# A change to a kernel

A Trainium2 kernel in Tile. Each change is traced through the code before it is run; then its result is given, and at the end why.

## The reference

~~~python
import numpy as np
import jax
import jax.numpy as jnp
def _softmax(x, axis=-1):
    return jax.nn.softmax(x, axis=axis)
def _gelu(x):
    return jax.nn.gelu(x, approximate=True)
def _silu(x):
    return jax.nn.silu(x)
def _sigmoid(x):
    return jax.nn.sigmoid(x)
def _layernorm(x, axis=-1, eps=1e-05):
    m = jnp.mean(x, axis=axis, keepdims=True)
    v = jnp.var(x, axis=axis, keepdims=True)
    return (x - m) / jnp.sqrt(v + eps)
def _scatter_add(tgt, idx, src, axis=0):
    return tgt.at[idx].add(src)
def _segment_sum(src, seg, n):
    return jax.ops.segment_sum(src, seg, n)
kernel_name = 'mk_seq_preln_d1_jaxref_r4_332231'
def setup_inputs(seed: int=0):
    np.random.seed(seed)
    _w = jnp.asarray
    def _L0_attn_setup():
        import jax, jax.numpy as jnp
        import numpy as np
        B, S, QD = (2, 1024, 512)
        H, D = (32, 64)
        INNER = H * D
        key = jax.random.key(seed)
        ks = jax.random.split(key, 6)
        scale = 1.0 / np.sqrt(QD)
        return {'hidden_states': jax.random.normal(ks[0], (B, S, QD), dtype=jnp.float32), 'Wq': jax.random.normal(ks[1], (QD, INNER), dtype=jnp.float32) * scale, 'Wk': jax.random.normal(ks[2], (QD, INNER), dtype=jnp.float32) * scale, 'Wv': jax.random.normal(ks[3], (QD, INNER), dtype=jnp.float32) * scale, 'Wo': jax.random.normal(ks[4], (INNER, QD), dtype=jnp.float32) * (1.0 / np.sqrt(INNER)), 'bo': jax.random.normal(ks[5], (QD,), dtype=jnp.float32) * 0.01}
    _L0_attn_in = _L0_attn_setup()
    def _L0_ffn_setup():
        import jax, jax.numpy as jnp
        import numpy as np
        E, TOP_K, D, H = (8, 2, 512, 352)
        B, S = (2, 512)
        key = jax.random.key(seed)
        ks = jax.random.split(key, 8)
        x = jax.random.normal(ks[0], (B, S, D), dtype=jnp.float32)
        gate_w = jax.random.normal(ks[1], (E, D), dtype=jnp.float32) * (1.0 / np.sqrt(D))
        gate_b = jax.random.normal(ks[2], (E,), dtype=jnp.float32) * 0.01
        bias = jnp.zeros((E,), dtype=jnp.float32)
        w1 = jax.random.normal(ks[3], (E, H, D), dtype=jnp.float32) * (1.0 / np.sqrt(D))
        b1 = jax.random.normal(ks[4], (E, H), dtype=jnp.float32) * 0.01
        w2 = jax.random.normal(ks[5], (E, D, H), dtype=jnp.float32) * (1.0 / np.sqrt(H))
        b2 = jax.random.normal(ks[6], (E, D), dtype=jnp.float32) * 0.01
        return {'x': x, 'gate_w': gate_w, 'gate_b': gate_b, 'bias': bias, 'w1': w1, 'b1': b1, 'w2': w2, 'b2': b2}
    _L0_ffn_in = _L0_ffn_setup()
    _d = {'L0_attn_hidden_states': _L0_attn_in['hidden_states'], 'L0_attn_Wq': _L0_attn_in['Wq'], 'L0_attn_Wk': _L0_attn_in['Wk'], 'L0_attn_Wv': _L0_attn_in['Wv'], 'L0_attn_Wo': _L0_attn_in['Wo'], 'L0_attn_bo': _L0_attn_in['bo'], 'L0_ffn_gate_w': _L0_ffn_in['gate_w'], 'L0_ffn_gate_b': _L0_ffn_in['gate_b'], 'L0_ffn_bias': _L0_ffn_in['bias'], 'L0_ffn_w1': _L0_ffn_in['w1'], 'L0_ffn_b1': _L0_ffn_in['b1'], 'L0_ffn_w2': _L0_ffn_in['w2'], 'L0_ffn_b2': _L0_ffn_in['b2']}
    _x0 = _d['L0_attn_hidden_states']
    _d['L0_attn_hidden_states'] = jax.random.normal(jax.random.fold_in(jax.random.key(seed), 1), (1, 2048, 512), dtype=_x0.dtype)
    del _x0
    return _d
def reference(L0_attn_hidden_states, L0_attn_Wq, L0_attn_Wk, L0_attn_Wv, L0_attn_Wo, L0_attn_bo, L0_ffn_gate_w, L0_ffn_gate_b, L0_ffn_bias, L0_ffn_w1, L0_ffn_b1, L0_ffn_w2, L0_ffn_b2):
    def _L0_attn_ref(hidden_states, Wq, Wk, Wv, Wo, bo):
        import jax, jax.numpy as jnp
        import numpy as np
        B, S, QD = (2, 1024, 512)
        H, D = (32, 64)
        INNER = H * D
        b, s, _ = hidden_states.shape
        def proj(W):
            return (hidden_states @ W).reshape(b, s, H, D).transpose(0, 2, 1, 3)
        q = jax.nn.relu(proj(Wq))
        k = jax.nn.relu(proj(Wk))
        v = proj(Wv)
        kv = jnp.einsum('bhsd,bhse->bhde', k, v)
        qkv = jnp.einsum('bhsd,bhde->bhse', q, kv)
        key_sum = k.sum(axis=2)
        normalizer = jnp.einsum('bhsd,bhd->bhs', q, key_sum)
        normalizer = jnp.clip(normalizer, 1e-06, None)[..., None]
        out = qkv / normalizer
        out = out.transpose(0, 2, 1, 3).reshape(b, s, INNER)
        return out @ Wo + bo
    def _L0_ffn_ref(x, gate_w, gate_b, bias, w1, b1, w2, b2):
        import jax, jax.numpy as jnp
        import numpy as np
        E, TOP_K, D, H = (8, 2, 512, 352)
        B, S = (2, 512)
        b, s, d = x.shape
        xf = x.reshape(-1, d)
        scores = xf @ gate_w.T + gate_b + bias
        top_scores, top_idx = jax.lax.top_k(scores, TOP_K)
        gates = jax.nn.softmax(top_scores, axis=-1)
        comb = jnp.sum(jax.nn.one_hot(top_idx, E, dtype=gates.dtype) * gates[..., None], axis=1)
        h = jax.nn.silu(jnp.einsum('td,ehd->teh', xf, w1) + b1)
        y = jnp.einsum('teh,edh->ted', h, w2) + b2
        out = jnp.einsum('ted,te->td', y, comb)
        return out.reshape(b, s, d)
    x = L0_attn_hidden_states
    x = x + _L0_attn_ref(_layernorm(x, axis=-1), L0_attn_Wq, L0_attn_Wk, L0_attn_Wv, L0_attn_Wo, L0_attn_bo)
    x = x + _L0_ffn_ref(_layernorm(x, axis=-1), L0_ffn_gate_w, L0_ffn_gate_b, L0_ffn_bias, L0_ffn_w1, L0_ffn_b1, L0_ffn_w2, L0_ffn_b2)
    return x
_drawn_inputs = setup_inputs
def setup_inputs(seed=0):
    import zlib
    import numpy as np
    out = dict(_drawn_inputs(seed))
    spreads = {'L0_ffn_bias': (0.0, 0.1)}
    factors = {'L0_ffn_b1': 8.0, 'L0_ffn_b2': 8.0}
    for name, (base, spread) in spreads.items():
        noise = np.random.default_rng([zlib.crc32(name.encode()), seed]).standard_normal(out[name].shape)
        drawn = base * np.exp(spread * noise) if base else spread * noise
        out[name] = jnp.asarray(drawn.astype(out[name].dtype))
    for name, factor in factors.items():
        out[name] = (out[name] * factor).astype(out[name].dtype)
    return out
~~~

## The kernel

This version passes the check below.

~~~python
from contextlib import ExitStack
import concourse.bass as bass
import concourse.tile as tile
from concourse import mybir
from concourse.bass import ds, ts
from concourse.masks import make_identity
from concourse._compat import with_exitstack
FP = mybir.dt.float32
FR = mybir.dt.float32r
BF = mybir.dt.bfloat16
I32 = mybir.dt.int32
U32 = mybir.dt.uint32
AF = mybir.ActivationFunctionType
ALU = mybir.AluOpType
AX = mybir.AxisListType
PSUM = bass.MemoryType.PSUM
DRAM = bass.MemoryType.DRAM
P = 128
N_TRASH = P
@with_exitstack
def linear_attention__then__moe_kernel(
    ctx: ExitStack,
    tc: tile.TileContext,
    x: bass.AP,
    wq: bass.AP,
    wk: bass.AP,
    wv: bass.AP,
    wo: bass.AP,
    bo: bass.AP,
    gate_w: bass.AP,
    gate_b: bass.AP,
    bias: bass.AP,
    w1: bass.AP,
    b1: bass.AP,
    w2: bass.AP,
    b2: bass.AP,
    out: bass.AP,
):
    nc = tc.nc
    S, C = x.shape
    INNER = wq.shape[1]
    E, HF = b1.shape
    D = 64
    CC = C // P
    NT = S // P
    TB = 512
    TT = TB // P
    NB = S // TB
    QW = 512
    NQ = INNER // QW
    PP = QW // P
    HQ = QW // D
    NH = -(-HF // P)
    HL = HF - (NH - 1) * P
    NTT = 2 * NT + E - 1
    J = NT
    EPS = 1e-5
    F1B = 3
    G1 = 8
    F1 = -(-(2 * G1 * P - E * (P - 1)) // P) // 2 * 2
    assert E * J == P
    const = ctx.enter_context(tc.tile_pool(name="const", bufs=1))
    fp1 = ctx.enter_context(tc.tile_pool(name="fp1", bufs=1))
    dram = ctx.enter_context(tc.tile_pool(name="dram", bufs=1, space=DRAM))
    ps = ctx.enter_context(tc.tile_pool(name="ps", bufs=2, space=PSUM))
    KB = 256
    W1N = E * CC * HF
    W2N = E * NH * C
    AREA = 2 * W1N + W2N
    area = const.tile([P, AREA], FR, name="area")
    def region(kb, n):
        return area[:, kb * KB : kb * KB + n]
    xT = [
        region(k0, 16 * KB).rearrange("p (l c s) -> p l c s", l=2, c=CC) for k0 in (0, 16, 32, 88)
    ]
    slot_s = [
        region(k0, 16 * KB).rearrange("p (c l n) -> p c l n", c=CC, l=2) for k0 in (48, 104)
    ]
    slot_n = [
        region(k0, 16 * KB).rearrange("p (c l n) -> p c l n", c=CC, l=2) for k0 in (64, 120)
    ]
    kvt = region(80, 4 * KB).rearrange("p (l a b) -> p l a b", l=2, a=PP)
    stage = region(84, 4 * KB).rearrange("p (l n) -> p l n", l=2)
    wos = [region(k0, 4 * KB).rearrange("p (l n) -> p l n", l=2) for k0 in (80, 84)]
    w1a = [
        area[:, l * W1N : (l + 1) * W1N].rearrange("p (e c h) -> p e c h", e=E, c=CC)
        for l in range(2)
    ]
    w1f = [area[:, l * W1N : (l + 1) * W1N] for l in range(2)]
    w2h = area[:, 2 * W1N :].rearrange("p (e k n) -> p e k n", e=E, k=NH)
    xnd = dram.tile([NT, P, 2, C], FR, name="xnd")
    kvd = dram.tile([NQ, P, 2, PP, P], FR, name="kvd")
    x1d = dram.tile([NT, P, C], FP, name="x1d")
    w1d = dram.tile([2, P, W1N], FR, name="w1d")
    xg_d = dram.tile([S, C + E], FP, name="xg_d")
    xg_1 = dram.tile([G1 * P, C + E], FP, name="xg_1")
    hd = dram.tile([F1, P, HF], FP, name="hd")
    def acc_bank(name):
        return ps.tile([P, 512], FP, tag="acc", bufs=4, name=name)
    def mm_bank(name):
        return ps.tile([P, 512], FP, tag="mm", bufs=2, name=name)
    def aux_bank(name):
        return ps.tile([P, 512], FP, tag="aux", bufs=2, name=name)
    def mm3(o, lhs, rhs, start, stop):
        (lh, ll), (rh, rl) = lhs, rhs
        nc.tensor.matmul(o, lh, rh, start=start, stop=False)
        nc.tensor.matmul(o, lh, rl, start=False, stop=False)
        nc.tensor.matmul(o, ll, rh, start=False, stop=stop)
    def split(hi, lo, src):
        nc.scalar.copy(hi, src)
        nc.vector.tensor_sub(lo, src, hi.bitcast(FP))
    def words(engine, o, i):
        engine.dma_start(o.bitcast(FP), i.bitcast(FP))
    ident = const.tile([P, P], FP, name="ident")
    make_identity(nc, ident)
    eps = const.tile([P, 1], FP, name="eps")
    nc.vector.memset(eps, EPS)
    nc.scalar.activation(const.tile([P, 1], FP, tag="sd", bufs=2, name="sd"), eps, AF.Sqrt)
    rc = ctx.enter_context(tc.tile_pool(name="rc", bufs=1))
    frp = ctx.enter_context(tc.tile_pool(name="frp", bufs=1))
    attn = ExitStack()
    fpb = attn.enter_context(tc.tile_pool(name="fpb", bufs=1))
    frw = attn.enter_context(tc.tile_pool(name="frw", bufs=1))
    xs = {}
    def load_x(t):
        xs[t] = fpb.tile([P, C], FP, tag="x", bufs=3, name="xt")
        nc.sync.dma_start(xs[t], x[ts(t, P), :])
    raws = {}
    def raw_load(key, src):
        raws[key] = fpb.tile([P, 512], FP, tag="raw", bufs=4, name="raw")
        nc.sync.dma_start(raws[key], src)
    def raw_split(key, hi, lo):
        split(hi, lo, raws.pop(key))
    load_x(0)
    for c in range(CC):
        raw_load(("k", 0, c), wk[ts(c, P), ts(0, QW)])
    load_x(1)
    def norm(xt, dst, on_act=False):
        st = const.tile([P, 6], FP, tag="st", bufs=2, name="st")
        nc.vector.bn_stats(st, xt)
        mv = const.tile([P, 2], FP, tag="mv", bufs=2, name="mv")
        nc.vector.bn_aggr(mv, st)
        sd = const.tile([P, 1], FP, tag="sd", bufs=2, name="sd")
        nc.scalar.activation(sd, mv[:, 1:2], AF.Sqrt, bias=eps)
        rs = const.tile([P, 1], FP, tag="rs", bufs=2, name="rs")
        nc.vector.reciprocal(rs, sd)
        if on_act:
            mr = const.tile([P, 1], FP, tag="mr", bufs=2, name="mr")
            nc.vector.tensor_scalar(mr, mv[:, 0:1], rs, -1.0, ALU.mult, ALU.mult)
            nc.scalar.activation(dst, xt, AF.Identity, bias=mr, scale=rs)
        else:
            nc.vector.tensor_scalar(dst, xt, mv[:, 0:1], rs, ALU.subtract, ALU.mult)
    def transpose4(src, name):
        tp = aux_bank(name)
        tp3 = tp.rearrange("p (c s) -> p c s", c=4)
        for c in range(4):
            nc.tensor.transpose(tp3[:, c, :], src[:, ts(c, P)], ident)
        return tp3
    xns, gacc, kts, kacc = {}, {}, {}, {}
    def a_norm(t):
        xn = fpb.tile([P, C], FP, tag="xn", bufs=3, name="xn")
        norm(xs.pop(t), xn)
        xns[t] = frw.tile([P, 2, C], FR, tag="xs", bufs=3, name="xn_hl")
        split(xns[t][:, 0, :], xns[t][:, 1, :], xn)
        words(nc.sync, xnd[t], xns[t])
        tp3 = transpose4(xn, "xtp")
        b, tt = divmod(t, TT)
        split(xT[b][:, 0, :, ts(tt, P)], xT[b][:, 1, :, ts(tt, P)], tp3)
    def a_xn(s):
        xns[s] = frw.tile([P, 2, C], FR, tag="xs", bufs=3, name="xn_hl")
        words(nc.sync, xns[s], xnd[s % NT])
    def xt_parts(t, c):
        b, tt = divmod(t, TT)
        return xT[b][:, 0, c, ts(tt, P)], xT[b][:, 1, c, ts(tt, P)]
    def parts(slot, c):
        return slot[:, c, 0, :], slot[:, c, 1, :]
    def a_k(s):
        j, t = divmod(s, NT)
        pk = mm_bank("pk")
        for c in range(CC):
            mm3(pk, xt_parts(t, c), parts(slot_s[j % 2], c), c == 0, c == CC - 1)
        k = frp.tile([P, 2, QW], FR, tag="kk", bufs=2, name="k")
        nc.scalar.activation(k[:, 0, :], pk, AF.Relu)
        nc.vector.scalar_tensor_tensor(
            k[:, 1, :], pk, 0.0, k[:, 0, :].bitcast(FP), ALU.max, ALU.subtract
        )
        kts[s] = k
        if t == 0:
            kacc[j] = fpb.tile([P, QW], FP, tag="kacc", bufs=2, name="kacc")
            nc.vector.tensor_scalar_max(kacc[j], pk, 0.0)
        else:
            nc.vector.scalar_tensor_tensor(kacc[j], pk, 0.0, kacc[j], ALU.max, ALU.add)
    def a_g(s):
        j, t = divmod(s, NT)
        if t == 0:
            gacc[j] = [acc_bank(f"g{c}") for c in range(CC)]
        k, xn = kts.pop(s), xns.pop(s)
        for c in range(CC):
            mm3(
                gacc[j][c], (xn[:, 0, ts(c, P)], xn[:, 1, ts(c, P)]), (k[:, 0, :], k[:, 1, :]),
                t == 0, t == NT - 1,
            )
        if t == NT - 1:
            for c in range(CC):
                split(slot_n[1][:, c, 0, :], slot_n[1][:, c, 1, :], gacc[j][c])
    ksb = {}
    def a_kv(j):
        pkv = aux_bank("pkv").rearrange("p (a b) -> p a b", a=PP)
        for p in range(PP):
            for c in range(CC):
                w, g = slot_n[0][:, c], slot_n[1][:, c]
                mm3(
                    pkv[:, p, :], (w[:, 0, ts(p, P)], w[:, 1, ts(p, P)]),
                    (g[:, 0, ts(p, P)], g[:, 1, ts(p, P)]), c == 0, c == CC - 1,
                )
        for r in range(0, P, D):
            o = slice(r, r + D)
            split(kvt[o, 0, :, o], kvt[o, 1, :, o], pkv[o, :, o])
        words(nc.sync, kvd[j], kvt)
        pks = aux_bank("pks")
        nc.tensor.matmul(pks, ones, kacc[j], start=True, stop=True)
        ksb[j] = fpb.tile([P, QW], FP, tag="ksb", bufs=NQ, name="ksb")
        nc.scalar.copy(ksb[j], pks)
    qs, qTs, x1s, xn2s, x2Ts, ms = {}, {}, {}, {}, {}, {}
    def b_x1(s):
        j, t = divmod(s, NT)
        x1s[s] = fpb.tile([P, C], FP, tag="x1", bufs=4, name="x1")
        if j == 0:
            nc.sync.dma_start(x1s[s], x[ts(t, P), :])
            nc.gpsimd.tensor_add(x1s[s], x1s[s], bo_b)
        else:
            nc.sync.dma_start(x1s[s], x1d[t])
    def b_q(s):
        j, t = divmod(s, NT)
        pq = mm_bank("pq")
        for c in range(CC):
            mm3(pq, xt_parts(t, c), parts(slot_s[j % 2], c), c == 0, c == CC - 1)
        q = fpb.tile([P, QW], FP, tag="x", bufs=3, name="q")
        nc.scalar.activation(q, pq, AF.Relu)
        qs[s] = q
    def b_n(s):
        j, t = divmod(s, NT)
        q = qs[s]
        q3 = q.rearrange("p (h d) -> p h d", h=HQ)
        qk = fpb.tile([P, QW], FP, tag="kacc", bufs=2, name="qk")
        (nc.gpsimd if j == NQ - 1 else nc.vector).tensor_mul(qk, q, ksb[j])
        n = rc.tile([P, HQ, 1], FP, tag="n", bufs=2, name="n")
        nc.vector.tensor_reduce(n, qk.rearrange("p (h d) -> p h d", h=HQ), AX.X, ALU.add)
        nc.vector.tensor_scalar_max(n, n, 1e-6)
        nc.vector.reciprocal(n, n)
        qn = fpb.tile([P, QW], FP, tag="xn", bufs=3, name="qn")
        nc.vector.tensor_tensor(
            qn.rearrange("p (h d) -> p h d", h=HQ), q3, n.to_broadcast([P, HQ, D]), ALU.mult
        )
        qs[s] = qn
    def b_t(s):
        tp3 = transpose4(qs.pop(s), "qtp")
        qT = frw.tile([P, 2, PP, P], FR, tag="xs", bufs=3, name="qT")
        split(qT[:, 0], qT[:, 1], tp3)
        qTs[s] = qT
    def b_m(j, p):
        if p == 0:
            ms[j] = frp.tile([P, 2, PP, P], FR, tag="kk", bufs=2, name="kv_sb")
            words(nc.sync, ms[j], kvd[j])
        kv, w = ms[j], wos[p % 2]
        raw_split(("o", j, p), w[:, 0, :], w[:, 1, :])
        pm = aux_bank("pm")
        mm3(pm, (kv[:, 0, p, :], kv[:, 1, p, :]), (w[:, 0, :], w[:, 1, :]), True, True)
        m = slot_n[j % 2][:, p]
        split(m[:, 0, :], m[:, 1, :], pm)
    def b_o(s):
        j, t = divmod(s, NT)
        po = acc_bank("po")
        qT = qTs.pop(s)
        for p in range(PP):
            mm3(po, (qT[:, 0, p, :], qT[:, 1, p, :]), parts(slot_n[j % 2], p), p == 0, p == PP - 1)
        x1 = x1s[s]
        nc.vector.tensor_add(x1, x1, po)
        if j < NQ - 1:
            nc.sync.dma_start(x1d[t], x1s.pop(s))
        else:
            nc.sync.dma_start(out[ts(t, P), :], x1)
            xn2 = fp1.tile([P, C], FP, tag="f1", bufs=F1B, name="xn2")
            norm(x1s.pop(s), xn2, on_act=True)
            nc.sync.dma_start(xg_d[ts(t, P), 0:C], xn2)
            if t < G1:
                nc.sync.dma_start(xg_1[ts(t, P), 0:C], xn2)
            xn2s[t] = xn2
    def b_t2(t):
        tp3 = transpose4(xn2s.pop(t), "x2tp")
        x2T = frp.tile([P, CC, P], FP, tag="kk", bufs=2, name="x2T")
        nc.scalar.copy(x2T, tp3)
        x2Ts[t] = x2T
    route, mks = {}, {}
    def b_s(t):
        x2T = x2Ts.pop(t)
        pg = acc_bank("pg")
        for c in range(CC):
            nc.tensor.matmul(pg[:, 0:E], x2T[:, c, :], gw[:, c, :], start=c == 0, stop=c == CC - 1)
        sc = rc.tile([P, E], FP, tag="sc", bufs=2, name="sc")
        nc.vector.tensor_add(sc, pg[:, 0:E], gsum)
        top = rc.tile([P, 8], FP, tag="top", bufs=2, name="top")
        nc.vector.max(top, sc)
        at = rc.tile([P, 8], U32, tag="at", bufs=2, name="at")
        nc.vector.max_index(at, top, sc)
        ef = rc.tile([P, 2, 1], FP, tag="ef", bufs=3, name="ef")
        nc.vector.tensor_copy(ef[:, :, 0], at[:, 0:2])
        mk = rc.tile([P, 2, E], BF, tag="mk", bufs=TT + 2, name="mk")
        nc.vector.tensor_tensor(
            mk, iota8.to_broadcast([P, 2, E]), ef.to_broadcast([P, 2, E]), ALU.is_equal
        )
        nc.vector.tensor_sub(dif[:, t : t + 1], top[:, 0:1], top[:, 1:2])
        m = rc.tile([P, E], BF, tag="m", bufs=2, name="m")
        nc.vector.tensor_add(m, mk[:, 0, :], mk[:, 1, :])
        route[t], mks[t] = (ef, m), mk
    def b_r(t):
        ef, m = route[t]
        mk = mks[t]
        pr = acc_bank("pr")
        nc.tensor.matmul(pr[:, 0:E], upper, m, start=True, stop=False)
        nc.tensor.matmul(pr[:, 0:E], ones_bf, macc, start=False, stop=True)
        nc.vector.tensor_add(macc, macc, m)
        mr = rc.tile([P, 2, E], FP, tag="mr", bufs=2, name="mr")
        nc.vector.tensor_tensor(
            mr, mk, pr[:, 0:E].rearrange("p (a e) -> p a e", a=1).to_broadcast([P, 2, E]), ALU.mult
        )
        rk = rc.tile([P, 2, 1], FP, tag="rk", bufs=2, name="rk")
        nc.vector.tensor_reduce(rk, mr, AX.X, ALU.add)
        jf = rc.tile([P, 2, 1], FP, tag="jf", bufs=2, name="jf")
        nc.vector.tensor_scalar(jf, rk, 1.0 / P, -(P - 1) / (2.0 * P), ALU.mult, ALU.add)
        nc.vector.tensor_scalar(jf, jf, 12582912.0, 12582912.0, ALU.add, ALU.subtract)
        pos = rc.tile([P, 2, 1], FP, tag="pos", bufs=2, name="pos")
        nc.vector.scalar_tensor_tensor(pos, jf, -float(P), rk, ALU.mult, ALU.add)
        ej = rc.tile([P, 2, 1], FP, tag="ej", bufs=2, name="ej")
        nc.vector.scalar_tensor_tensor(ej, ef, float(J), jf, ALU.mult, ALU.add)
        oh = frp.tile([P, 2, 2, P], FR, tag="hT", bufs=2, name="oh")
        for n in range(2):
            nc.gpsimd.tensor_scalar(oh[:, n, 0, :], iota, ej[:, n, :], None, ALU.is_equal)
            nc.gpsimd.tensor_scalar(
                oh[:, n, 1, :], iota, pos[:, n, :], tok1[:, t : t + 1], ALU.is_equal, ALU.mult
            )
        route[t] = oh
    tabs = {}
    ptab = {}
    def b_tab(t):
        g, first, last = (0, 0, G1 - 1) if t < G1 else (1, G1, NT - 1)
        if t == first:
            ptab[g] = acc_bank("ptab")
        oh = route.pop(t)
        for n in range(2):
            nc.tensor.matmul(
                ptab[g][:, 0:P], oh[:, n, 0, :], oh[:, n, 1, :],
                start=(t == first and n == 0), stop=(t == last and n == 1),
            )
        if t == last:
            tabs[g] = rc.tile([P, P], FR, name=f"tab{g}")
            nc.scalar.copy(tabs[g], ptab.pop(g)[:, 0:P])
    def b_gates(b):
        g = rc.tile([P, 2, TT], FP, tag="g", bufs=2, name="g")
        for n in range(2):
            nc.scalar.activation(g[:, n, :], dif[:, ts(b, TT)], AF.Sigmoid, scale=1.0 - 2.0 * n)
        for tt in range(TT):
            t = b * TT + tt
            mk = mks[t]
            cb = rc.tile([P, E], FP, tag="cb", bufs=2, name="cb")
            nc.vector.tensor_scalar(cb, mk[:, 0, :], g[:, 0, tt : tt + 1], None, ALU.mult)
            nc.vector.scalar_tensor_tensor(
                cb, mk[:, 1, :], g[:, 1, tt : tt + 1], cb, ALU.mult, ALU.add
            )
            nc.sync.dma_start(xg_d[ts(t, P), C : C + E], cb)
            if t < G1:
                nc.sync.dma_start(xg_1[ts(t, P), C : C + E], cb)
    ones = fpb.tile([P, P], FP, name="ones")
    nc.gpsimd.memset(ones, 1.0)
    ones_bf = rc.tile([P, P], BF, name="ones_bf")
    nc.gpsimd.memset(ones_bf, 1.0)
    upper = rc.tile([P, P], BF, name="upper")
    nc.gpsimd.affine_select(
        out=upper, in_=ones_bf, compare_op=ALU.is_gt, fill=0.0, base=0, pattern=[[1, P]],
        channel_multiplier=-1,
    )
    def temp():
        return fp1.tile([P, C + E], FP, tag="f1", bufs=F1B, name="temp")
    def iota_fp(name, shape, pattern, base, mult, dt=FP):
        ti = temp()[:, 0 : shape[1]].bitcast(I32)
        nc.gpsimd.iota(ti, pattern=pattern, base=base, channel_multiplier=mult)
        tf = rc.tile(shape, dt, name=name)
        nc.gpsimd.tensor_copy(tf, ti)
        return tf
    iota = iota_fp("iota", [P, P], [[1, P]], 0, 0, BF)
    iota8 = iota[:, 0:E].rearrange("p (a e) -> p a e", a=1)
    tok1 = iota_fp("tok1", [P, NT], [[P, NT]], 1, 1)
    part = iota_fp("part", [P, 1], [[0, 1]], 0, 1)
    e_of = rc.tile([P, 1], FP, name="e_of")
    nc.vector.tensor_scalar(e_of, part, 1.0 / J, -(J - 1) / (2.0 * J), ALU.mult, ALU.add)
    nc.vector.tensor_scalar(e_of, e_of, 12582912.0, 12582912.0, ALU.add, ALU.subtract)
    j_of = rc.tile([P, 1], FP, name="j_of")
    nc.vector.scalar_tensor_tensor(j_of, e_of, -float(J), part, ALU.mult, ALU.add)
    j128 = rc.tile([P, 1], FP, name="j128")
    nc.vector.tensor_scalar_mul(j128, j_of, float(P))
    j128f = rc.tile([P, 1], FP, name="j128f")
    nc.vector.tensor_scalar_add(j128f, j128, float(P - 1))
    trow = rc.tile([P, 1], FP, name="trow")
    nc.vector.tensor_scalar_add(trow, part, float(S + 1))
    j01 = const.tile([P, 2], FP, name="j01")
    for n in range(2):
        nc.vector.tensor_scalar(j01[:, n : n + 1], j_of, float(n), None, ALU.is_equal)
    e_bf = rc.tile([P, 1], BF, name="e_bf")
    nc.vector.tensor_copy(e_bf, e_of)
    same = rc.tile([P, E], FP, name="same")
    nc.vector.tensor_scalar(same, iota[:, 0:E], e_of, None, ALU.is_equal)
    pick = rc.tile([P, E, J], BF, name="pick")
    nc.vector.memset(pick, 0.0)
    nc.vector.tensor_copy(
        pick[:, :, 0:2], same.rearrange("p (e a) -> p e a", a=1).to_broadcast([P, E, 2])
    )
    macc = rc.tile([P, E], BF, name="macc")
    nc.vector.memset(macc, 0.0)
    dif = rc.tile([P, NT], FP, name="dif")
    gb = temp()[:, 0 : 2 * E].rearrange("p (l e) -> p l e", l=2)
    nc.gpsimd.dma_start(gb[:, 0, :], gate_b.partition_broadcast(P))
    nc.gpsimd.dma_start(gb[:, 1, :], bias.partition_broadcast(P))
    gsum = const.tile([P, E], FP, name="gsum")
    nc.gpsimd.tensor_add(gsum, gb[:, 0, :], gb[:, 1, :])
    gw = rc.tile([P, CC, E], FP, name="gw")
    nc.gpsimd.dma_start(gw, gate_w.rearrange("(c p) e -> p c e", p=P))
    bo_b = fpb.tile([P, C], FP, name="bo_b")
    nc.gpsimd.dma_start(bo_b, bo.partition_broadcast(P))
    b1m = const.tile([P, HF], FR, name="b1m")
    b1r = temp()[:, 0:HF]
    for e in range(E):
        nc.gpsimd.dma_start(b1r[e * J : (e + 1) * J, :], b1[e].partition_broadcast(J))
    b1h = temp()[:, 0:HF]
    nc.gpsimd.tensor_copy(b1m, b1r)
    nc.gpsimd.tensor_copy(b1h, b1m.bitcast(FP))
    nc.gpsimd.tensor_sub(b1r, b1r, b1h)
    nc.gpsimd.tensor_scalar(b1h, b1h, j01[:, 0:1], None, ALU.mult)
    nc.gpsimd.tensor_scalar(b1r, b1r, j01[:, 1:2], None, ALU.mult)
    nc.gpsimd.tensor_add(b1m, b1h, b1r)
    nc.gpsimd.memset(area[:, 80 * KB : 84 * KB].bitcast(FP), 0.0)
    trash = temp()[:, 0:C]
    nc.gpsimd.memset(trash, 0.0)
    nc.gpsimd.dma_start(out[S : S + N_TRASH, :], trash)
    for c in range(CC):
        raw_split(("k", 0, c), slot_s[0][:, c, 0, :], slot_s[0][:, c, 1, :])
    a_norm(0)
    n_w1 = W1N // 512
    for s in range(NQ * NT):
        j, t = divmod(s, NT)
        if j == 0:
            if t + 2 < NT:
                load_x(t + 2)
            if t + 1 < NT:
                a_norm(t + 1)
        if s + 1 >= NT and s + 1 < NQ * NT:
            a_xn(s + 1)
        if t == 8 and j + 1 < NQ:
            for c in range(CC):
                raw_load(("k", j + 1, c), wk[ts(c, P), ts(j + 1, QW)])
        if t in (9, 10, 11, 12) and j + 1 < NQ:
            c = t - 9
            w = slot_s[(j + 1) % 2]
            raw_split(("k", j + 1, c), w[:, c, 0, :], w[:, c, 1, :])
        if t == 9 and j == NQ - 1:
            for c in range(CC):
                raw_load(("q", 0, c), wq[ts(c, P), ts(0, QW)])
        if t in (10, 11, 12, 13) and j == NQ - 1:
            c = t - 10
            raw_split(("q", 0, c), slot_s[0][:, c, 0, :], slot_s[0][:, c, 1, :])
        if t == 12:
            for c in range(CC):
                raw_load(("v", j, c), wv[ts(c, P), ts(j, QW)])
        if t in (13, 14):
            for c in (2 * t - 26, 2 * t - 25):
                raw_split(("v", j, c), slot_n[0][:, c, 0, :], slot_n[0][:, c, 1, :])
        w = s - NT
        if 0 <= w < n_w1:
            if w == 0:
                raw_load(("w1", 0), w1[:, ts(0, 512)])
            raw_split(("w1", w), stage[:, 0, :], stage[:, 1, :])
            for l in range(2):
                words(nc.sync, w1d[l][:, ts(w, 512)], stage[:, l, :])
            if w + 1 < n_w1:
                raw_load(("w1", w + 1), w1[:, ts(w + 1, 512)])
        a_k(s)
        if s:
            a_g(s - 1)
        if j and t == 2:
            a_kv(j - 1)
    b_x1(0)
    b_x1(1)
    a_g(NQ * NT - 1)
    def load_o(j, p):
        raw_load(("o", j, p), wo[j * QW + p * P : j * QW + (p + 1) * P, :])
    def load_w1(l, e):
        n = CC * HF
        words(nc.gpsimd, w1f[l][:, e * n : (e + 1) * n], w1d[l][:, e * n : (e + 1) * n])
    def tail(s):
        t2 = s - (NQ - 1) * NT
        for lag, f in ((3, b_t2), (4, b_s), (5, b_r), (6, b_tab)):
            if 0 <= t2 - lag < NT:
                f(t2 - lag)
                if f is b_s and (t2 - lag) % TT == TT - 1:
                    b_gates((t2 - lag) // TT)
    NI = NTT + NTT % 2
    idx = const.tile([P, 2, NI], I32, name="idx")
    eid = const.tile([1, NI], I32, name="eid")
    sel2 = const.tile([P, NI, 1], FR, name="sel2")
    emask = const.tile([P, NI, E], BF, name="emask")
    taken = rc.tile([P, 1], FP, name="taken")
    def assign(g):
        i0, i1 = ((0, F1), (F1, NI))[g]
        n = i1 - i0
        wide = rc.tile([P, E, J], BF, tag="wide", bufs=1, name="wide")
        nc.vector.tensor_copy(
            wide, macc.rearrange("p (e a) -> p e a", a=1).to_broadcast([P, E, J])
        )
        pn = acc_bank("pn")
        nc.tensor.matmul(
            pn[:, 0:1], wide.rearrange("p e j -> p (e j)"), ones_bf[:, 0:1], start=True, stop=True
        )
        used = rc.tile([P, 1], FP, tag="used", bufs=2, name="used")
        if g == 0:
            nc.vector.tensor_tensor(used, pn[:, 0:1], j128f, ALU.is_gt)
        else:
            nc.vector.tensor_tensor(used, pn[:, 0:1], j128, ALU.is_gt)
            nc.vector.tensor_sub(used, used, taken)
        pi = acc_bank("pi")
        used_bf = rc.tile([P, 1], BF, tag="used_bf", bufs=2, name="used_bf")
        nc.vector.tensor_copy(used_bf, used)
        nc.tensor.matmul(pi[:, 0:1], upper, used_bf, start=True, stop=True)
        nth = rc.tile([P, 1], FP, tag="nth", bufs=2, name="nth")
        nc.vector.tensor_copy(nth, pi[:, 0:1])
        sel = rc.tile([P, NI], FR, tag="sel", bufs=1, name="sel")[:, 0:n]
        nc.vector.tensor_scalar(sel, iota[:, 0:n], nth, used, ALU.is_equal, ALU.mult)
        sel_bf = rc.tile([P, NI], BF, tag="sel_bf", bufs=1, name="sel_bf")[:, 0:n]
        nc.vector.tensor_scalar(sel_bf, iota[:, 0:n], nth, used, ALU.is_equal, ALU.mult)
        if g == 0:
            nc.vector.tensor_scalar(taken, nth, float(F1), used, ALU.is_lt, ALU.mult)
        pt = acc_bank("pt")
        for k in range(g + 1):
            nc.tensor.matmul(pt[:, 0:n], tabs[k], sel, start=k == 0, stop=k == g)
        nc.vector.tensor_scalar(idx[:, 0, i0:i1], pt[:, 0:n], 1.0, 0.0, ALU.subtract, ALU.max)
        pad = rc.tile([P, NI], FP, tag="pad", bufs=1, name="pad")[:, 0:n]
        nc.vector.tensor_scalar(pad, pt[:, 0:n], 0.0, trow, ALU.is_equal, ALU.mult)
        nc.vector.scalar_tensor_tensor(
            idx[:, 1, i0:i1], pt[:, 0:n], -1.0, pad, ALU.add, ALU.add
        )
        pe = acc_bank("pe")
        nc.tensor.matmul(pe[0:1, 0:n], e_bf, sel_bf, start=True, stop=True)
        nc.vector.tensor_copy(eid[:, i0:i1], pe[0:1, 0:n])
        po2 = mm_bank("po2")
        nc.tensor.matmul(
            po2[:, 0:n], pick.rearrange("p e j -> p (e j)"), sel_bf, start=True, stop=True
        )
        nc.scalar.copy(sel2[:, i0:i1, 0], po2[:, 0:n])
        sele = rc.tile([P, NI, E], BF, tag="sele", bufs=1, name="sele")[:, 0:n]
        nc.vector.tensor_tensor(
            sele, sel_bf.rearrange("p (i a) -> p i a", a=1).to_broadcast([P, n, E]),
            same.rearrange("p (a e) -> p a e", a=1).to_broadcast([P, n, E]), ALU.mult,
        )
        pm = mm_bank("pm")
        nc.tensor.matmul(
            pm[:, 0 : n * E], ones_bf, sele.rearrange("p i e -> p (i e)"), start=True, stop=True
        )
        nc.scalar.copy(emask[:, i0:i1].rearrange("p i e -> p (i e)"), pm[:, 0 : n * E])
    NS = NQ * NT
    for s in range(NS + 2):
        j, t = divmod(s, NT)
        if s + 2 < NS:
            b_x1(s + 2)
        if s < NS:
            b_q(s)
            b_n(s)
        if s == 0:
            for p in range(PP):
                load_o(0, p)
        if s == 1:
            a_kv(NQ - 1)
            for p in range(PP):
                b_m(0, p)
        if 2 <= s < NS + 2:
            b_o(s - 2)
        if 1 <= s < NS + 1:
            b_t(s - 1)
        if j < NQ - 1:
            if t == 4:
                for c in range(CC):
                    raw_load(("q", j + 1, c), wq[ts(c, P), ts(j + 1, QW)])
            if t in (5, 6, 7, 8):
                c = t - 5
                w = slot_s[(j + 1) % 2]
                raw_split(("q", j + 1, c), w[:, c, 0, :], w[:, c, 1, :])
            if t == 9:
                for p in range(PP):
                    load_o(j + 1, p)
            if t in (10, 11, 12, 13):
                b_m(j + 1, t - 10)
        tail(s)
        if s == (NQ - 1) * NT + G1 - 1 + 6:
            assign(0)
        for l, e, t0 in (
            (0, 0, 5), (0, 1, 5), (1, 1, 6), (1, 2, 6), (1, 3, 7), (1, 4, 7), (1, 5, 8), (1, 6, 8),
            (1, 7, 9), (0, 2, 9), (0, 3, 10), (0, 4, 10), (0, 5, 13), (0, 6, 13), (0, 7, 14), (1, 0, 14),
        ):
            if s == (NQ - 1) * NT + t0:
                load_w1(l, e)
    attn.close()
    cw = ctx.enter_context(tc.tile_pool(name="cw", bufs=1, reuse_waits="tile"))
    w2l = cw.tile([P, E, NH, C], FR, name="w2l")
    raw2 = {}
    def load_w2(e, k):
        n = P if k < NH - 1 else HL
        raw2[e, k] = cw.tile([P, C], FP, tag="y", bufs=2, name="raw2")
        nc.sync.dma_start(raw2[e, k][:n, :], w2[e, k * P : k * P + n, :])
        if k == NH - 1:
            nc.sync.dma_start(raw2[e, k][n : n + 1, :], b2[e : e + 1, :])
    def split_w2(e, k):
        n = P if k < NH - 1 else HL + 1
        split(w2h[:n, e, k, :], w2l[:n, e, k, :], raw2.pop((e, k))[:n, :])
    pieces = [(e, k) for e in range(E) for k in range(NH)]
    def prep_w2(n):
        for i in range(n):
            if pieces:
                load_w2(*pieces[0])
                split_w2(*pieces.pop(0))
    HB = 2
    hbuf = cw.tile([P, HB, NH * P], FP, name="hbuf")
    nc.vector.memset(hbuf[:, :, HF:], 0.0)
    nc.vector.memset(hbuf[:, :, HF : HF + 1], 1.0)
    gates = const.tile([P, NI], FP, name="gates")
    xgs, xgTs, hTs, hslot = {}, {}, {}, {}
    n_h = 0
    def c_e(i):
        return ds(
            nc.values_load(
                eid[0:1, i : i + 1], engines=[mybir.EngineType.PE], min_val=0, max_val=E - 1,
                skip_runtime_bounds_check_because="it is the number of one of the E experts, or 0",
            ),
            1,
        )
    def c_x(i):
        xg = fp1.tile([P, C + E], FP, tag="f1", bufs=F1B, name="xg")
        rows = xg_1 if i < F1 else xg_d
        nc.gpsimd.indirect_dma_start(
            xg, None, rows[:, :], bass.IndirectOffsetOnAxis(idx[:, 0, i : i + 1].bitcast(U32), 0)
        )
        xgs[i] = xg
    def c_t(i):
        xg = xgs.pop(i)
        tp3 = transpose4(xg, "xgtp")
        xgT = frp.tile([P, 2, CC, P], FR, tag="kk", bufs=2, name="xgT")
        split(xgT[:, 0], xgT[:, 1], tp3)
        xgTs[i] = xgT
        ge = const.tile([P, E], FP, tag="ge", bufs=2, name="ge")
        nc.vector.tensor_mul(ge, xg[:, C : C + E], emask[:, i, :])
        nc.vector.tensor_reduce(gates[:, i : i + 1], ge, AX.X, ALU.add)
    def h_slot(i):
        nonlocal n_h
        hslot[i] = hbuf[:, n_h % HB, :]
        n_h += 1
        return hslot[i]
    def c_h(i):
        e = c_e(i)
        xgT = xgTs.pop(i)
        ph = mm_bank("ph")
        for c in range(CC):
            mm3(
                ph[:, 0:HF], (xgT[:, 0, c, :], xgT[:, 1, c, :]), (w1a[0][:, e, c, :], w1a[1][:, e, c, :]),
                c == 0, False,
            )
        nc.tensor.matmul(
            ph[:, 0:HF], sel2[:, i, :].to_broadcast([P, P]), b1m, start=False, stop=True
        )
        nc.scalar.activation(h_slot(i)[:, 0:HF], ph[:, 0:HF], AF.Silu)
    def h_out(i):
        nc.sync.dma_start(hd[i], hslot.pop(i)[:, 0:HF])
    def h_in(i):
        nc.sync.dma_start(h_slot(i)[:, 0:HF], hd[i])
    def c_ht(i):
        h = hslot.pop(i)
        tp = aux_bank("htp").rearrange("p (k s) -> p k s", k=4)
        for k in range(NH):
            nc.tensor.transpose(tp[:, k, :], h[:, ts(k, P)], ident)
        hT = frp.tile([P, 2, NH, P], FR, tag="hT", bufs=2, name="hT")
        split(hT[:, 0], hT[:, 1], tp[:, 0:NH, :])
        hTs[i] = hT
    def c_y(i):
        e = c_e(i)
        hT = hTs.pop(i)
        py = acc_bank("py")
        for k in range(NH):
            n = P if k < NH - 1 else HL + 1
            mm3(
                py, (hT[:n, 0, k, :], hT[:n, 1, k, :]), (w2h[:n, e, k, :], w2l[:n, e, k, :]),
                k == 0, k == NH - 1,
            )
        ys = cw.tile([P, C], FP, tag="y", bufs=2, name="ys")
        nc.vector.tensor_scalar(ys, py, gates[:, i : i + 1], None, ALU.mult)
        nc.gpsimd.indirect_dma_start(
            out[:, :], bass.IndirectOffsetOnAxis(idx[:, 1, i : i + 1].bitcast(U32), 0), ys, None,
            compute_op=ALU.add,
        )
    c_x(0)
    c_x(1)
    c_t(0)
    for i in range(F1):
        if i % 2 == 0 and NS + 2 + i // 2 < NS + 6:
            tail(NS + 2 + i // 2)
        if i == F1 - 1:
            assign(1)
        c_h(i)
        h_out(i)
        if i + 1 < F1:
            c_t(i + 1)
        if i + 2 < F1:
            c_x(i + 2)
        prep_w2(3)
    prep_w2(len(pieces))
    lead = 3
    for i in range(lead):
        h_in(i)
        c_ht(i)
        if i == 0:
            c_x(F1)
            c_x(F1 + 1)
        c_y(i)
    c_t(F1)
    late = lead
    for i in range(F1, NTT + 1):
        if i < NTT:
            c_h(i)
        if i + 1 < NTT:
            c_t(i + 1)
        if i + 2 < NTT:
            c_x(i + 2)
        if i > F1:
            c_y(i - 1)
        if i % 2 == 0 and late < F1:
            h_in(late)
            c_ht(late)
            c_y(late)
            late += 1
        if i < NTT:
            c_ht(i)
_SHAPE = (1, 2048, 512)
def kernel(**inputs):
    import numpy as np
    import concourse.bacc as bacc
    from concourse.bass_utils import run_bass_kernel_spmd
    a = {n: np.asarray(v) for n, v in inputs.items()}
    x = a["L0_attn_hidden_states"]
    w1 = a["L0_ffn_w1"]
    e, h, d = w1.shape
    given = {
        "x": x.reshape(x.shape[0] * x.shape[1], x.shape[2]),
        "wq": a["L0_attn_Wq"],
        "wk": a["L0_attn_Wk"],
        "wv": a["L0_attn_Wv"],
        "wo": a["L0_attn_Wo"],
        "bo": a["L0_attn_bo"],
        "gate_w": a["L0_ffn_gate_w"].T,
        "gate_b": a["L0_ffn_gate_b"],
        "bias": a["L0_ffn_bias"],
        "w1": w1.reshape(e, h, d // P, P).transpose(3, 0, 2, 1).reshape(P, -1),
        "b1": a["L0_ffn_b1"],
        "w2": a["L0_ffn_w2"].transpose(0, 2, 1),
        "b2": a["L0_ffn_b2"],
    }
    nc = bacc.Bacc(
        "TRN2", target_bir_lowering=False, num_devices=1, dynamic_dma_scratch_size=2048
    )
    arrays, args = {}, []
    for name, v in given.items():
        v = np.ascontiguousarray(v)
        arrays[f"in_{name}"] = v
        args.append(
            nc.dram_tensor(f"in_{name}", v.shape, mybir.dt.from_np(v.dtype), kind="ExternalInput").ap()
        )
    rows = _SHAPE[1] + N_TRASH
    args.append(nc.dram_tensor("out_0", (rows, _SHAPE[2]), FP, kind="ExternalOutput").ap())
    with tile.TileContext(nc) as tc:
        linear_attention__then__moe_kernel(tc, *args)
    r = run_bass_kernel_spmd(nc, [arrays], core_ids=[0])
    return r.results[0]["out_0"][: _SHAPE[1]].reshape(_SHAPE)
~~~

## The check

Each version is built for the chip and then run in the instruction-level simulator with its race detector on. The run must end, and the outputs must be finite and agree with the reference within bounds. A version can fail by a data race, a semaphore race, a deadlock, NaN or inf, wrong values, a read of memory that it has not written, or a refusal by the build. The simulator fills memory that was never written with NaN and refuses most reads of bytes that still belong to an earlier tile. Tile gives a tile its slot at its first write; tiles of one tag take their slots in the order in which the code first writes them, while other ready work may be reordered; a deadlock over slots is found when the kernel is built.

## Change 1, to the kernel above

~~~diff
--- before.py
+++ after.py
@@ -1,4 +1,5 @@
 from contextlib import ExitStack
+from itertools import chain, repeat
 import concourse.bass as bass
 import concourse.tile as tile
 from concourse import mybir
@@ -135,7 +136,7 @@
     for c in range(CC):
         raw_load(("k", 0, c), wk[ts(c, P), ts(0, QW)])
     load_x(1)
-    def norm(xt, dst, on_act=False):
+    def norm(xt, dst):
         st = const.tile([P, 6], FP, tag="st", bufs=2, name="st")
         nc.vector.bn_stats(st, xt)
         mv = const.tile([P, 2], FP, tag="mv", bufs=2, name="mv")
@@ -144,12 +145,19 @@
         nc.scalar.activation(sd, mv[:, 1:2], AF.Sqrt, bias=eps)
         rs = const.tile([P, 1], FP, tag="rs", bufs=2, name="rs")
         nc.vector.reciprocal(rs, sd)
-        if on_act:
-            mr = const.tile([P, 1], FP, tag="mr", bufs=2, name="mr")
-            nc.vector.tensor_scalar(mr, mv[:, 0:1], rs, -1.0, ALU.mult, ALU.mult)
-            nc.scalar.activation(dst, xt, AF.Identity, bias=mr, scale=rs)
-        else:
-            nc.vector.tensor_scalar(dst, xt, mv[:, 0:1], rs, ALU.subtract, ALU.mult)
+        nc.vector.tensor_scalar(dst, xt, mv[:, 0:1], rs, ALU.subtract, ALU.mult)
+    def norm_act(xt, total, dst):
+        nm = const.tile([P, 1], FP, tag="nm", bufs=2, name="nm")
+        nc.vector.tensor_scalar_mul(nm, total, -1.0 / C)
+        ss = const.tile([P, 1], FP, tag="ss", bufs=2, name="ss")
+        nc.scalar.activation(dst, xt, AF.Square, bias=nm, accum_out=ss)
+        sd = const.tile([P, 1], FP, tag="sd", bufs=2, name="sd")
+        nc.scalar.activation(sd, ss, AF.Sqrt, bias=eps, scale=1.0 / C)
+        rs = const.tile([P, 1], FP, tag="rs", bufs=2, name="rs")
+        nc.vector.reciprocal(rs, sd)
+        nr = const.tile([P, 1], FP, tag="nr", bufs=2, name="nr")
+        nc.vector.tensor_mul(nr, nm, rs)
+        nc.scalar.activation(dst, xt, AF.Identity, bias=nr, scale=rs)
     def transpose4(src, name):
         tp = aux_bank(name)
         tp3 = tp.rearrange("p (c s) -> p c s", c=4)
@@ -243,7 +251,7 @@
         q = qs[s]
         q3 = q.rearrange("p (h d) -> p h d", h=HQ)
         qk = fpb.tile([P, QW], FP, tag="kacc", bufs=2, name="qk")
-        (nc.gpsimd if j == NQ - 1 else nc.vector).tensor_mul(qk, q, ksb[j])
+        nc.vector.tensor_mul(qk, q, ksb[j])
         n = rc.tile([P, HQ, 1], FP, tag="n", bufs=2, name="n")
         nc.vector.tensor_reduce(n, qk.rearrange("p (h d) -> p h d", h=HQ), AX.X, ALU.add)
         nc.vector.tensor_scalar_max(n, n, 1e-6)
@@ -274,14 +282,16 @@
         qT = qTs.pop(s)
         for p in range(PP):
             mm3(po, (qT[:, 0, p, :], qT[:, 1, p, :]), parts(slot_n[j % 2], p), p == 0, p == PP - 1)
-        x1 = x1s[s]
-        nc.vector.tensor_add(x1, x1, po)
+        x1 = x1s.pop(s)
         if j < NQ - 1:
-            nc.sync.dma_start(x1d[t], x1s.pop(s))
+            nc.vector.tensor_add(x1, x1, po)
+            nc.sync.dma_start(x1d[t], x1)
         else:
+            total = const.tile([P, 1], FP, tag="total", bufs=2, name="total")
+            nc.vector.scalar_tensor_tensor(x1, po, 1.0, x1, ALU.mult, ALU.add, accum_out=total)
             nc.sync.dma_start(out[ts(t, P), :], x1)
             xn2 = fp1.tile([P, C], FP, tag="f1", bufs=F1B, name="xn2")
-            norm(x1s.pop(s), xn2, on_act=True)
+            norm_act(x1, total, xn2)
             nc.sync.dma_start(xg_d[ts(t, P), 0:C], xn2)
             if t < G1:
                 nc.sync.dma_start(xg_1[ts(t, P), 0:C], xn2)
@@ -305,7 +315,7 @@
         nc.vector.max_index(at, top, sc)
         ef = rc.tile([P, 2, 1], FP, tag="ef", bufs=3, name="ef")
         nc.vector.tensor_copy(ef[:, :, 0], at[:, 0:2])
-        mk = rc.tile([P, 2, E], BF, tag="mk", bufs=TT + 2, name="mk")
+        mk = rc.tile([P, 2, E], BF, tag="mk", bufs=NT - G1 + 4, name="mk")
         nc.vector.tensor_tensor(
             mk, iota8.to_broadcast([P, 2, E]), ef.to_broadcast([P, 2, E]), ALU.is_equal
         )
@@ -335,8 +345,8 @@
         nc.vector.scalar_tensor_tensor(ej, ef, float(J), jf, ALU.mult, ALU.add)
         oh = frp.tile([P, 2, 2, P], FR, tag="hT", bufs=2, name="oh")
         for n in range(2):
-            nc.gpsimd.tensor_scalar(oh[:, n, 0, :], iota, ej[:, n, :], None, ALU.is_equal)
-            nc.gpsimd.tensor_scalar(
+            nc.vector.tensor_scalar(oh[:, n, 0, :], iota, ej[:, n, :], None, ALU.is_equal)
+            nc.vector.tensor_scalar(
                 oh[:, n, 1, :], iota, pos[:, n, :], tok1[:, t : t + 1], ALU.is_equal, ALU.mult
             )
         route[t] = oh
@@ -355,21 +365,26 @@
         if t == last:
             tabs[g] = rc.tile([P, P], FR, name=f"tab{g}")
             nc.scalar.copy(tabs[g], ptab.pop(g)[:, 0:P])
-    def b_gates(b):
-        g = rc.tile([P, 2, TT], FP, tag="g", bufs=2, name="g")
+    def b_gates(last):
+        t0 = 0 if last < G1 else G1
+        n_t = last + 1 - t0
+        g = rc.tile([P, 2, NT - G1], FP, tag="g", bufs=1, name="g")
         for n in range(2):
-            nc.scalar.activation(g[:, n, :], dif[:, ts(b, TT)], AF.Sigmoid, scale=1.0 - 2.0 * n)
-        for tt in range(TT):
-            t = b * TT + tt
-            mk = mks[t]
-            cb = rc.tile([P, E], FP, tag="cb", bufs=2, name="cb")
-            nc.vector.tensor_scalar(cb, mk[:, 0, :], g[:, 0, tt : tt + 1], None, ALU.mult)
+            nc.scalar.activation(
+                g[:, n, 0:n_t], dif[:, t0 : last + 1], AF.Sigmoid, scale=1.0 - 2.0 * n
+            )
+        cb = rc.tile([P, NT - G1, E], FP, tag="cb", bufs=1, name="cb")
+        for t in range(t0, last + 1):
+            mk, i = mks[t], t - t0
+            nc.vector.tensor_scalar(cb[:, i], mk[:, 0, :], g[:, 0, i : i + 1], None, ALU.mult)
             nc.vector.scalar_tensor_tensor(
-                cb, mk[:, 1, :], g[:, 1, tt : tt + 1], cb, ALU.mult, ALU.add
+                cb[:, i], mk[:, 1, :], g[:, 1, i : i + 1], cb[:, i], ALU.mult, ALU.add
             )
-            nc.sync.dma_start(xg_d[ts(t, P), C : C + E], cb)
-            if t < G1:
-                nc.sync.dma_start(xg_1[ts(t, P), C : C + E], cb)
+        for rows in (xg_d, xg_1) if last < G1 else (xg_d,):
+            nc.sync.dma_start(
+                rows[t0 * P : (last + 1) * P, C : C + E].rearrange("(t p) e -> p t e", p=P),
+                cb[:, 0:n_t],
+            )
     ones = fpb.tile([P, P], FP, name="ones")
     nc.gpsimd.memset(ones, 1.0)
     ones_bf = rc.tile([P, P], BF, name="ones_bf")
@@ -500,8 +515,8 @@
         for lag, f in ((3, b_t2), (4, b_s), (5, b_r), (6, b_tab)):
             if 0 <= t2 - lag < NT:
                 f(t2 - lag)
-                if f is b_s and (t2 - lag) % TT == TT - 1:
-                    b_gates((t2 - lag) // TT)
+                if f is b_s and t2 - lag in (G1 - 1, NT - 1):
+                    b_gates(t2 - lag)
     NI = NTT + NTT % 2
     idx = const.tile([P, 2, NI], I32, name="idx")
     eid = const.tile([1, NI], I32, name="eid")
@@ -525,6 +540,7 @@
         else:
             nc.vector.tensor_tensor(used, pn[:, 0:1], j128, ALU.is_gt)
             nc.vector.tensor_sub(used, used, taken)
+        yield
         pi = acc_bank("pi")
         used_bf = rc.tile([P, 1], BF, tag="used_bf", bufs=2, name="used_bf")
         nc.vector.tensor_copy(used_bf, used)
@@ -537,6 +553,7 @@
         nc.vector.tensor_scalar(sel_bf, iota[:, 0:n], nth, used, ALU.is_equal, ALU.mult)
         if g == 0:
             nc.vector.tensor_scalar(taken, nth, float(F1), used, ALU.is_lt, ALU.mult)
+        yield
         pt = acc_bank("pt")
         for k in range(g + 1):
             nc.tensor.matmul(pt[:, 0:n], tabs[k], sel, start=k == 0, stop=k == g)
@@ -559,12 +576,14 @@
             sele, sel_bf.rearrange("p (i a) -> p i a", a=1).to_broadcast([P, n, E]),
             same.rearrange("p (a e) -> p a e", a=1).to_broadcast([P, n, E]), ALU.mult,
         )
+        yield
         pm = mm_bank("pm")
         nc.tensor.matmul(
             pm[:, 0 : n * E], ones_bf, sele.rearrange("p i e -> p (i e)"), start=True, stop=True
         )
         nc.scalar.copy(emask[:, i0:i1].rearrange("p i e -> p (i e)"), pm[:, 0 : n * E])
     NS = NQ * NT
+    steps = chain(assign(0), assign(1), repeat(None))
     for s in range(NS + 2):
         j, t = divmod(s, NT)
         if s + 2 < NS:
@@ -597,8 +616,8 @@
             if t in (10, 11, 12, 13):
                 b_m(j + 1, t - 10)
         tail(s)
-        if s == (NQ - 1) * NT + G1 - 1 + 6:
-            assign(0)
+        if s >= (NQ - 1) * NT + G1 - 1 + 6:
+            next(steps)
         for l, e, t0 in (
             (0, 0, 5), (0, 1, 5), (1, 1, 6), (1, 2, 6), (1, 3, 7), (1, 4, 7), (1, 5, 8), (1, 6, 8),
             (1, 7, 9), (0, 2, 9), (0, 3, 10), (0, 4, 10), (0, 5, 13), (0, 6, 13), (0, 7, 14), (1, 0, 14),
@@ -707,8 +726,8 @@
     for i in range(F1):
         if i % 2 == 0 and NS + 2 + i // 2 < NS + 6:
             tail(NS + 2 + i // 2)
-        if i == F1 - 1:
-            assign(1)
+        if i >= F1 - 1:
+            next(steps)
         c_h(i)
         h_out(i)
         if i + 1 < F1:
@@ -725,6 +744,7 @@
             c_x(F1)
             c_x(F1 + 1)
         c_y(i)
+        next(steps)
     c_t(F1)
     late = lead
     for i in range(F1, NTT + 1):
~~~

### Trace

1. Hunks in order.
 - Import of `chain, repeat`.
 - `norm` loses its ACT branch. New `norm_act` uses const tags `nm`, `ss`, `nr`, plus `sd`, `rs`.
 - `b_n`: `qk` multiply always on Vector.
 - `b_o`: `x1s.pop` moved up; last pass adds with `accum_out=total`.
 - `mk` bufs 6 to NT-G1+4 = 12.
 - `oh` built on Vector.
 - `b_gates(last)`: one `g` [P,2,8], one `cb` [P,8,8], one DMA per destination tensor.
 - `tail` calls it at t = 7 and 15.
 - `assign` becomes a generator with three yields; `steps` chains `assign(0)`, `assign(1)`, `repeat(None)`.
 - `next(steps)` at s >= 61, at i >= F1-1, and in the lead loop.

2. Constants. S=2048, NT=16, NQ=4, NS=64, E=8, J=16, G1=8. 2·8·128 - 8·127 = 1032, ceil over 128 is 9, made even is 8, so F1=8. NTT=39, NI=40.

3. `norm_act`. `total` is the row sum of x1, so nm = -mean. Square(x + nm) with `accum_out=ss` gives the sum of squared deviations; Sqrt(ss/C + eps) is the standard deviation. nr = -mean·rs, and Identity(x·rs + nr) is the layernorm. The `AF.Square` pass writes `dst`, then Identity overwrites it on the same engine, with Tile tracking the overlap. The numbers agree with `norm`.

4. `b_o` final add: `scalar_tensor_tensor(x1, po, 1.0, x1, ...)` has one PSUM tensor and one SBUF tensor, both from partition 0. The Trainium skill's PSUM page allows a Vector instruction at most one PSUM tensor input; one is used. `x1` stays referenced after the pop, so the DMA and `norm_act` have their operand.

5. `oh` on Vector: `iota` is bf16 SBUF; `pos[:, n, :]` and `tok1[:, t]` are both fp32, so the two pointer scalars share a dtype. Output FR in SBUF. Legal.

6. Gates. `b_gates(7)` runs in tail at t2=11 (s=59), after `b_s(7)`; mks 0..7 exist. `b_gates(15)` runs at s=48+19=67, issued at i=2 of the F1 loop, with mks 8..15. With 12 slots, tile 12's mask takes tile 0's slot after the first gate batch. Nothing closes a cycle. `dif[:, t0:last+1]` is 8 columns and n_t=8. The row-block rearrange puts row t·128+p at cb[p,t], as before. `xg_1` gates land at s=59, before `c_x(0)`. `xg_d` is first gathered at `c_x(F1)`, after s=67.

7. Space, near enough to the limit to add. Slots rounded to 32 bytes: const 143296 (area alone 34816·4 = 139264), fp1 3·2080 = 6240, frp 14336, rc about 5632, then the larger of attn (43520+12288 = 55808) and cw (49152+4096+3072 = 56320). Sum 225824. 224 KiB less the 2048-byte scratch is 227328. It fits by at most 1504, if the rounding is as assumed.

8. The generator. Three yields make four segments. A: counts from `macc` to `used`. B: `pi`, `nth`, `sel`, `taken`. C: `pt`, `idx`, `eid`, `sel2`, `sele`. D: `pm`, `emask`. Calls of `next(steps)`:
 - s=61: A of g=0.
 - s=62: B of g=0.
 - s=63: C of g=0.
 - s=64: D of g=0; the generator then ends without yielding, so `chain` goes straight into `assign(1)` and runs its A up to its first yield.
 - s=65: B of g=1.
 - i=7: C of g=1.
 - lead i=0: D of g=1.

9. Does C of g=1 find `tabs[1]`? `b_tab(15)` is at t2=21, s=69, which is `tail(NS+2+3)` at i=6. C runs at i=7, so the key exists. D of g=1 precedes `c_t(F1)`, which reads `emask[:, 8]`. `c_y(0..2)` use columns below F1. Those close.

10. Does A of g=0 see the same `macc` as before? It runs at s=61 after `tail(61)`, exactly where the old call stood. Unchanged. `taken` is written in B of g=0 (s=62) before A of g=1 reads it (s=64).

11. Does A of g=1 see the full `macc`? `macc` grows in `b_r(t)` by `nc.vector.tensor_add(macc, macc, m)`, with lag 5. At s=64, t2=16, so `tail(64)` has run `b_r(11)`. `b_r(12)` comes at s=65, and 13, 14, 15 at s=66, 67, 68. The old code ran `assign(1)` at i=F1-1, after `tail(69)`, with all 16 tiles counted. Now `wide` copies `macc` with tiles 0..11 only: 12·256 = 3072 of 4096 pairs. Tile orders the read after the writes traced before it, and the later additions follow it. No later line recomputes `used`.

12. Effect. `used = pn > j128` marks ceil(count/128) blocks per expert from partial counts. `tabs[1]` holds all positions, so a partly filled marked block still receives later tokens. The spare room in eight experts' last blocks is at most 8·127 = 1016 pairs, but 1024 pairs are added in tiles 12..15. So at least one block goes unmarked whatever the routing. With about 384 pairs counted and 512 final per expert, most experts should lose a block. Its tokens never enter `sel`, `pt` or `idx`, so their gate-weighted expert outputs are never added to `out`.

13. What do the freed slots do? Their `sel` columns are zero, so `pt`=0: `idx[:,0]`=0, `idx[:,1]` = -1 + S+1+p = S+p, the trash rows; `eid`=0, `emask`=0. Everything stays in bounds and finite. Nothing hangs: `c_e` reads 0.

14. Slots across yields: `used` has two buffers and g=0's is read at s=62 before g=1's second one is needed; `sel` and `sel_bf` (bufs=1) are rewritten in B of g=1, after D of g=0; `sele` is rewritten at i=7. No cycle arises.

15. Weighing. Build, space, masks, DMAs and the new norm hold. The one fault is certain on every schedule: the chained generator starts `assign(1)` in the same call that ends `assign(0)`, four tiles before the routing counts are complete. The forecast is finite output with missing expert contributions for many tokens.

Verdict before the run: it gives wrong values (chance of passing: 3 in 100).

### Result

The version gave wrong values.

~~~text
output 0 (1, 2048, 512): relative error 1.463e-01 (under 2e-2 is asked for); farthest at (0, 2044, 429): 0.8538429737091064 for -1.5169341564178467
~~~

## Trying a fix

Steps 8, 11 and 12 found it: `assign(1)` starts at s=64, before `b_r(12)` to `b_r(15)`. The 1.463e-01 error fits the lost blocks; row 2044 lies in tile 15, uncounted then. The repair must delay that start, yet write `idx` before `c_x(F1)`.

~~~diff
--- before.py
+++ after.py
@@ -584,5 +584,5 @@
         nc.scalar.copy(emask[:, i0:i1].rearrange("p i e -> p (i e)"), pm[:, 0 : n * E])
     NS = NQ * NT
-    steps = chain(assign(0), assign(1), repeat(None))
+    steps = chain(assign(0), repeat(None, 2), assign(1), repeat(None))
     for s in range(NS + 2):
         j, t = divmod(s, NT)
@@ -727,5 +727,5 @@
         if i % 2 == 0 and NS + 2 + i // 2 < NS + 6:
             tail(NS + 2 + i // 2)
-        if i >= F1 - 1:
+        if i >= F1 - 2:
             next(steps)
         c_h(i)
@@ -739,4 +739,5 @@
     lead = 3
     for i in range(lead):
+        next(steps)
         h_in(i)
         c_ht(i)
@@ -745,5 +746,4 @@
             c_x(F1 + 1)
         c_y(i)
-        next(steps)
     c_t(F1)
     late = lead
~~~

Two empty steps absorb the calls at s=64 and 65. The second assignment then counts at i=6, after `tail(69)`, and selects at i=7. Its third segment opens lead 0, before `c_x(F1)` reads `idx`; its fourth opens lead 1, before `c_t(F1)` reads `emask`. No tile is added, so the space total stands. The remaining risk is a second fault in the new norm or gates, hidden by the large error; their arithmetic looks right. Chance of passing: 90 in 100.

The patched version passed the check.

The run confirms the patch, not run on a chip; the norm and gate hunks were not tested alone. It cures the fault and keeps the segments apart, giving up only group 1 work at s=64 and 65. "Two empty steps absorb the calls": the one at s=64 first runs the last segment of `assign(0)`. Still to mend: at s=61 `macc` holds tile 8, `tabs[0]` only tiles 0 to 7.

## Why change 1 failed

The rule comes from the code: `used` for group 1 must be taken from counts over all 16 tiles, because nothing recomputes it. Before the change a plain call protected this: `assign(1)` ran whole at i=7, after `tail(69)`, with `b_r(15)` already traced.

A chip would compute the same wrong list, since the error is in program order (not run).

The trace in hindsight. The forecast of wrong values was right, and steps 8, 11 and 12 decided it. One statement in step 12 is false: `tabs[1]` does not hold all positions. `b_tab` puts tiles 0 to 7 in `tabs[0]` and tiles 8 to 15 in `tabs[1]`, and `pt` for group 1 sums the two products. The conclusion of step 12 stands, since that sum covers all 16 tiles.

Step 7 rests on an estimate ("rc about 5632") and an assumed rounding; that the version built and ran settles the space doubt.

Step 10 correctly calls the group 0 count unchanged but does not note that it includes tile 8. A block that only tile 8 fills is then marked full and, if it is among the first `F1` marked blocks, `taken`, while its tile 8 tokens are missing from `tabs[0]`. The kernel before the change has that flaw, and so does the patched version. Both passed, so no run shows whether these inputs meet it.

To carry over. When a call is turned into a generator advanced inside a loop and chained to another, list which segment each `next` runs, including the call that crosses from one generator into the next, and check that every running total it reads by then covers what that segment needs: here all 16 tiles for group 1, and only the tiles in `tabs[0]` for group 0.
